# A change to a kernel

A Trainium2 kernel in raw Bass. Each change is traced through the code before it is run; then its result is given, and at the end why.

## The inputs

From the reference program:

~~~python
kernel_name = 'mk_decoder_preln_d4_seqx_r8_af9fd2'
~~~

The reference program's inputs, by name, type and shape:

~~~text
x: float32 [4, 256, 128]
ctx_768: float32 [4, 1601, 96]
mask_BxS_bf1: bool [4, 256]
mask_BxS2_bf1: bool [4, 1601]
L0_attn_Wq: float32 [128, 128]
L0_attn_Wk: float32 [128, 128]
L0_attn_Wv: float32 [128, 128]
L0_attn_Wo: float32 [128, 128]
L0_attn_ln_g: float32 [128]
L0_attn_ln_b: float32 [128]
L0_attn_head_scales: float32 [8]
L0_attn_head_dirs: float32 [8, 3]
L0_xattn_Wq: float32 [128, 1024]
L0_xattn_Wk: float32 [96, 1024]
L0_xattn_Wv: float32 [96, 1024]
L0_xattn_Wout: float32 [1024, 128]
L0_xattn_bout: float32 [128]
L0_ffn_w1: float32 [512, 128]
L0_ffn_b1: float32 [512]
L0_ffn_w2: float32 [128, 512]
L0_ffn_b2: float32 [128]
L1_attn_W_qkv: float32 [384, 128]
L1_attn_W_out: float32 [128, 128]
L1_xattn_Wq: float32 [128, 128]
L1_xattn_bq: float32 [128]
L1_xattn_Wk: float32 [96, 128]
L1_xattn_bk: float32 [128]
L1_xattn_Wv: float32 [96, 128]
L1_xattn_bv: float32 [128]
L1_xattn_Wo: float32 [128, 128]
L1_xattn_bo: float32 [128]
L1_ffn_gate_w: float32 [16, 128]
L1_ffn_w1: float32 [16, 128, 512]
L1_ffn_w2: float32 [16, 512, 128]
L2_attn_Wq1: float32 [128, 128]
L2_attn_Wq2: float32 [128, 128]
L2_attn_Wk1: float32 [128, 128]
L2_attn_Wk2: float32 [128, 128]
L2_attn_Wv: float32 [128, 256]
L2_attn_Wc: float32 [256, 128]
L2_attn_lq1: float32 [16, 8]
L2_attn_lk1: float32 [16, 8]
L2_attn_lq2: float32 [16, 8]
L2_attn_lk2: float32 [16, 8]
L2_xattn_Wq: float32 [128, 128]
L2_xattn_Wk: float32 [96, 128]
L2_xattn_Wv: float32 [96, 128]
L2_xattn_W_film_in: float32 [128, 256]
L2_xattn_b_film_in: float32 [256]
L2_xattn_W_film_out: float32 [128, 256]
L2_xattn_b_film_out: float32 [256]
L2_xattn_g_norm_in: float32 [128]
L2_xattn_b_norm_in: float32 [128]
L2_xattn_g_norm_out: float32 [128]
L2_xattn_b_norm_out: float32 [128]
L2_xattn_g_ffn: float32 [128]
L2_xattn_b_ffn: float32 [128]
L2_xattn_W1: float32 [128, 512]
L2_xattn_b1: float32 [512]
L2_xattn_W2: float32 [512, 128]
L2_xattn_b2: float32 [128]
L2_xattn_log_dt: float32 [128]
L2_xattn_A_re: float32 [128, 64]
L2_xattn_A_im: float32 [128, 64]
L2_xattn_C_re: float32 [128, 64]
L2_xattn_C_im: float32 [128, 64]
L2_xattn_D_skip: float32 [128]
L2_xattn_mod_gate: float32 []
L2_ffn_conv_w: float32 [128, 128, 3]
L2_ffn_conv_b: float32 [128]
L2_ffn_wqkv: float32 [384, 128]
L2_ffn_bqkv: float32 [384]
L2_ffn_wo: float32 [128, 128]
L2_ffn_bo: float32 [128]
L2_ffn_ln1_g: float32 [128]
L2_ffn_ln1_b: float32 [128]
L2_ffn_gate_w: float32 [128, 8]
L2_ffn_gate_b: float32 [8]
L2_ffn_w1: float32 [8, 128, 512]
L2_ffn_b1: float32 [8, 512]
L2_ffn_w2: float32 [8, 512, 128]
L2_ffn_b2: float32 [8, 128]
L2_ffn_ln2_g: float32 [128]
L2_ffn_ln2_b: float32 [128]
L3_attn_ln1_w: float32 [128]
L3_attn_ln1_b: float32 [128]
L3_attn_ln2_w: float32 [128]
L3_attn_ln2_b: float32 [128]
L3_attn_modr_w1: float32 [128, 32]
L3_attn_modr_b1: float32 [32]
L3_attn_modr_w2: float32 [32, 1]
L3_attn_modr_b2: float32 [1]
L3_attn_m_in_w: float32 [128, 512]
L3_attn_m_conv_w: float32 [256, 4]
L3_attn_m_conv_b: float32 [256]
L3_attn_m_xproj_w: float32 [256, 33]
L3_attn_m_out_w: float32 [256, 128]
L3_attn_moe_r_w: float32 [128, 8]
L3_attn_moe_r_b: float32 [8]
L3_attn_moe_w1: float32 [8, 128, 512]
L3_attn_moe_b1: float32 [8, 512]
L3_attn_moe_w2: float32 [8, 512, 128]
L3_attn_moe_b2: float32 [8, 128]
L3_xattn_W_d2v: float32 [128, 96]
L3_xattn_b_d2v: float32 [128]
L3_xattn_W_img: float32 [128, 128]
L3_xattn_b_img: float32 [128]
L3_xattn_W_txt: float32 [128, 128]
L3_xattn_b_txt: float32 [128]
L3_xattn_W_att0: float32 [64, 128]
L3_xattn_b_att0: float32 [64]
L3_xattn_W_att1: float32 [64, 128]
L3_xattn_b_att1: float32 [64]
L3_xattn_W_f1: float32 [512, 256]
L3_xattn_b_f1: float32 [512]
L3_xattn_W_f2: float32 [128, 512]
L3_xattn_b_f2: float32 [128]
L3_ffn_ln1_g: float32 [128]
L3_ffn_ln1_b: float32 [128]
L3_ffn_ln2_g: float32 [128]
L3_ffn_ln2_b: float32 [128]
L3_ffn_Wq: float32 [128, 128]
L3_ffn_bq: float32 [128]
L3_ffn_Wk: float32 [128, 128]
L3_ffn_bk: float32 [128]
L3_ffn_Wv: float32 [128, 128]
L3_ffn_bv: float32 [128]
L3_ffn_Wo: float32 [128, 128]
L3_ffn_bo: float32 [128]
L3_ffn_Wr: float32 [128, 8]
L3_ffn_br: float32 [8]
L3_ffn_e_w1: float32 [8, 128, 512]
L3_ffn_e_b1: float32 [8, 512]
L3_ffn_e_w2: float32 [8, 512, 128]
L3_ffn_e_b2: float32 [8, 128]
~~~

## The kernel

This version passes the check below. Parts that the changes do not touch are left out, as marked.

~~~python
from contextlib import ExitStack, contextmanager
import concourse.bass as bass
import numpy as np
from concourse import mybir
F32 = mybir.dt.float32
BF16 = mybir.dt.bfloat16
U8 = mybir.dt.uint8
I32 = mybir.dt.int32
ALU = mybir.AluOpType
ACT = mybir.ActivationFunctionType
X = mybir.AxisListType.X
RADD = bass.bass_isa.ReduceOp.add
RMAX = bass.bass_isa.ReduceOp.max
P = 128
B, S, C = 4, 256, 128
TILES = B * S // P
TPB = S // P
N = B * S
# ... lines 19 to 29 left out
        self.banks = [[ctx.enter_context(nc.semaphore(f"bank{b}_signal{i}")) for i in range(SIGNALS)]
                      for b in range(2)]
# ... lines 32 to 36 left out
        self.identb = self.sb("identity_bf16", [P, P], BF16)
        self.future = self.sb("future_keys", [P, P], BF16)
# ... lines 39 to 50 left out
        self.ps = ctx.enter_context(nc.psum_tensor("banks", [P, 8, 512], F32))
# ... lines 52 to 60 left out
            def _(pool):
                pool.sem_clear(other)
# ... lines 63 to 73 left out
        self.engine, self.done, self.n = engine, done, 0
# ... lines 75 to 83 left out
def begin(k, first):
    with k.stage() as (block, signal):
# ... lines 86 to 88 left out
        def _(sp):
            sp.dma_start(k.x[:], k.dram["x"]).then_inc(loaded, 16)
            if first:
                k.weights.load(sp, first)
            sp.wait_ge(loaded, 16)
        @block.gpsimd
        def _(pool):
            step = Steps(pool, made)
            step.start(pool.memset(k.ident[:], 0.0))
            step.start(pool.memset(k.identb[:], 0.0))
            step.start(pool.memset(k.future[:], 0.0))
# ... lines 100 to 103 left out
            for m in (k.ident, k.identb):
                step.start(pool.affine_select(out=m[:], in_=m[:], compare_op=ALU.not_equal, fill=1.0, base=0,
                                              pattern=[[-1, P]], channel_multiplier=1))
            step.start(pool.affine_select(out=k.future[:], in_=k.future[:], compare_op=ALU.is_ge, fill=MASKED,
                                          base=0, pattern=[[-1, P]], channel_multiplier=1))
            step.start(pool.affine_select(out=k.keep[:], in_=k.keep[:], compare_op=ALU.is_ge, fill=0.0,
                                          base=0, pattern=[[1, P]], channel_multiplier=-1))
            step.start(pool.iota(k.count[:], [[1, P]], base=1, channel_multiplier=0, allow_small_or_imprecise_dtypes=True))
            step.start(pool.iota(k.number[:], [[1, 1]], base=1, channel_multiplier=1, allow_small_or_imprecise_dtypes=True))
        @block.vector
        def _(dve):
            if k.context_ahead:
                dve.memset(k.context_ahead.rows1[:, :, CD:CD + OVER], 0.0)
                dve.memset(k.context_ahead.rows1[:, :, CD + OVER:], 1.0)
                dve.memset(k.context_ahead.tail[0:CD], 0.0)
                dve.memset(k.context_ahead.tail[CD:CW], 1.0)
            dve.wait_ge(made, marks)
            dve.tensor_reduce(k.row31[:], k.ident[:, 31::32], X, ALU.add)
def refine_root(dve, step, root, value, work):
    step(dve.tensor_tensor(work, value, root, ALU.mult))
    step(dve.tensor_tensor(work, work, root, ALU.mult))
    step(dve.tensor_scalar(work, work, -0.5, 1.5, ALU.mult, ALU.add))
    step(dve.tensor_tensor(root, root, work, ALU.mult))
def normalise(k, src, dst, eps=1e-5, gain=None, shift=None):
    with k.stage() as (block, signal):
        own, var_ready, sd_ready = signal(), signal(), signal()
        @block.scalar
        def _(act):
            act.wait_ge(var_ready, 1)
            act.activation(k.sd[:], k.ve[:], ACT.Sqrt).then_inc(sd_ready, 1)
        @block.vector
        def _(dve):
            step = Steps(dve, own)
            for t in range(TILES):
                step.start(dve.bn_stats(k.stats[:, t, :], src[:, t, :]))
            step.settle()
            for t in range(TILES):
# ... lines 141 to 157 left out
        def _(pe):
            for t in range(TILES):
                pe.transpose(k.ps[:, t // 4, (t % 4) * P:(t % 4 + 1) * P], src[:, t, :], k.ident[:]).then_inc(turned, 1)
# ... lines 161 to 170 left out
def normalise_columns(k, src, rows, dstT, gain=None, shift=None, column_gain=None, column_shift=None, eps=1e-5, values=None, tiles=TILES):
# ... lines 172 to 175 left out
    with k.stage() as (block, signal):
        own, var_ready, sd_ready, scaled_by_dve, scaled_by_act, rooted, turned, cleared = (signal() for _ in range(8))
        @block.gpsimd
        def _(pool):
            if values:
                values.clear(pool, cleared)
# ... lines 182 to 235 left out
def linear_columns(k, jobs, values=None, tiles=TILES):
    items = [(j, half) for j in jobs for half in range(tiles // 4)]
    with k.stage() as (block, signal):
        product, by_act, by_dve, cleared = signal(), signal(), signal(), signal()
        @block.gpsimd
        def _(pool):
            if values:
                values.clear(pool, cleared)
# ... lines 244 to 279 left out
def linear_rows(k, parts, write, width, first=None, tiles=TILES):
    with k.stage() as (block, signal):
        product, own = signal(), signal()
        @block.tensor
        def _(pe):
            for t in range(tiles):
                o = k.ps[:, t, 0:width]
                for i, (src, w) in enumerate(parts):
                    mm = pe.matmul(o, src[:, t * P:(t + 1) * P], w, start=i == 0, stop=i == len(parts) - 1)
                mm.then_inc(product, 1)
        @block.vector
        def _(dve):
            step = Steps(dve, own)
            if first:
                first(dve, step)
# ... lines 295 to 298 left out
    def write(dve, step, t, product):
        dve.tensor_tensor(k.x[:, t, :], k.x[:, t, :], product, ALU.add)
    return write
def self_attention(k, ctx_name, qT, kT, v, y, heads, dv, causal=True):
    groups = heads // 4
    if causal:
        units = [(b, g, ((0, 0, 1), (1, P, 2))) for b in range(B) for g in range(groups)]
        width = 3 * P
    else:
        units = [(b, g, ((it, 0, TPB),)) for b in range(B) for g in range(groups) for it in range(TPB)]
        width = TPB * P
    spare = slice(width, width + P)
    turn_bank = 6 if causal else 0
    pairs = ((6, 2), (4, 0)) if causal else ()
    exponentials = len(pairs) or 1
    BOTH = groups * P
    with ExitStack() as ctx:
        low = k.sb(ctx_name + "_minus_max", [P, 2, 2, P], ctx=ctx)
        qs = k.sb(ctx_name + "_q_shifted", [P, 2, TPB * P], ctx=ctx)
        probs = k.sb(ctx_name + "_probs", [P, 2, 4, width], ctx=ctx)
        yT = k.sb(ctx_name + "_y_columns", [P, TILES, groups, P], ctx=ctx)
        rden = k.sb(ctx_name + "_reciprocal_sums", [P, TILES, heads], ctx=ctx)
        with k.stage() as (block, signal):
            scanned, reduced, turned, shifted, scored, exped, summed, copied, upright, recip, normed, cleared = (signal() for _ in range(12))
            seen = [sum(len(u[2]) for u in units[:n + 1]) for n in range(len(units))]
            def row(h):
                return slice(32 * h, 32 * h + 32)
            def queries(u, it):
                b, g, _ = units[u]
                return qT[:, g, b * S + it * P:b * S + (it + 1) * P]
            def keys(u, j, count=1):
                b, g, _ = units[u]
                return kT[:, g, b * S + j * P:b * S + (j + count) * P]
            def diagonals(bank):
                return k.ps[:, bank, 0:width].rearrange("p (c j) -> p c j", j=P)[:, 0:3:2, :]
            def twice(a):
                return a[:, None, :].broadcast_to([P, 2, P])
            @block.tensor
            def _(pe):
                def scan(u):
                    if u:
                        if causal:
                            pe.wait_ge(reduced, seen[u - 1])
                        else:
                            pe.wait_ge(shifted, u)
                    if causal:
                        for h in range(4):
                            pe.matmul(diagonals(h), k.identb[:], twice(k.future), start=True, stop=False)
                        for it, at, _ in units[u][2]:
                            for h in range(4):
                                pe.matmul(k.ps[:, h, 2 * it * P:(2 * it + 1) * P], queries(u, it)[row(h)], keys(u, it)[row(h)],
                                          start=False, stop=it == 1)
                        for h in range(4):
                            mm = pe.matmul(k.ps[:, h, P:2 * P], queries(u, 1)[row(h)], keys(u, 0)[row(h)], start=True, stop=True)
                    else:
                        (it, _, _), = units[u][2]
                        for h in range(4):
                            mm = pe.matmul(k.ps[:, h, 0:width], queries(u, it)[row(h)], keys(u, 0, TPB)[row(h)], start=True, stop=True)
                    mm.then_inc(scanned, 1)
                def score(u):
                    pe.wait_ge(shifted, u + 1)
                    if causal:
                        for h in (2, 3, 0, 1):
                            if h == 0 and u:
                                pe.wait_ge(copied, u)
                            pe.matmul(diagonals(4 + h), k.future[:], twice(k.identb), start=True, stop=False)
                    elif u:
                        pe.wait_ge(copied, u)
                    if causal:
                        for it, at, _ in units[u][2]:
                            for h in range(4):
                                pe.matmul(k.ps[:, 4 + h, 2 * it * P:(2 * it + 1) * P], keys(u, it)[row(h)],
                                          qs[row(h), u % 2, it * P:(it + 1) * P], start=False, stop=it == 1)
                        for h in range(4):
                            mm = pe.matmul(k.ps[:, 4 + h, P:2 * P], keys(u, 0)[row(h)], qs[row(h), u % 2, P:2 * P], start=True, stop=True)
                    else:
                        for j in range(TPB):
                            for h in range(4):
                                mm = pe.matmul(k.ps[:, 4 + h, j * P:(j + 1) * P], keys(u, j)[row(h)], qs[row(h), u % 2, 0:P],
                                               start=True, stop=True)
                    mm.then_inc(scored, 1)
                def turn(u):
                    pe.wait_ge(reduced, seen[u])
                    if u and causal:
                        pe.wait_ge(exped, 2 * u - 1)
                    for s in range(len(units[u][2])):
                        mm = pe.transpose(k.ps[:, turn_bank + s, spare], low[:, u % 2, s, :], k.ident[:])
                    mm.then_inc(turned, 1)
                def values(u):
                    b, g, segments = units[u]
                    pe.wait_ge(exped, exponentials * (u + 1))
                    for s, (it, at, count) in enumerate(segments):
                        for j in range(count):
                            for h in range(4):
                                mm = pe.matmul(k.ps[row(h), 4 + s, spare], v[:, b * TPB + j, 4 * g + h, :],
                                               probs[:, u % 2, h, at + j * P:at + (j + 1) * P], start=j == 0, stop=j == count - 1)
                    mm.then_inc(summed, 1)
                scan(0)
                turn(0)
                if causal:
                    scan(1)
                for u in range(len(units)):
                    if not causal and u + 1 < len(units):
                        scan(u + 1)
                    score(u)
                    if causal and u + 2 < len(units):
                        scan(u + 2)
                    if u + 1 < len(units):
                        turn(u + 1)
                    values(u)
                pe.wait_ge(copied, len(units))
                for t in range(TILES):
                    for g in range(groups):
                        mm = pe.transpose(k.ps[:, t, g * P:(g + 1) * P], yT[:, t, g, :], k.ident[:])
                    mm.then_inc(upright, 1)
            @block.scalar
            def _(act):
                for u, (b, g, segments) in enumerate(units):
                    act.wait_ge(scored, u + 1)
                    if u >= 2:
                        act.wait_ge(summed, u - 1)
                    for bank, h in pairs:
                        act.activation(probs[:, u % 2, h:h + 2], k.ps[:, bank:bank + 2, 0:width], ACT.Exp).then_inc(exped, 1)
                    if not causal:
                        act.activation(probs[:, u % 2], k.ps[:, 4:8, 0:width], ACT.Exp).then_inc(exped, 1)
                    act.wait_ge(summed, u + 1)
                    first, n = b * TPB + segments[0][0], len(segments)
                    act.copy(yT[:, first:first + n, g, :], k.ps[:, 4:4 + n, spare]).then_inc(copied, 1)
            @block.vector
            def _(dve):
                dve.memset(low[:], 0.0).then_inc(cleared, 1)
                dve.wait_ge(cleared, 1)
                def reduce(u):
                    dve.wait_ge(scanned, u + 1)
                    if u >= 2:
                        dve.wait_ge(turned, u - 1)
                    for s, (it, at, count) in enumerate(units[u][2]):
                        dve.tensor_reduce(low[:, u % 2, s, 31::32], k.ps[:, 0:4, at:at + count * P], X, ALU.max,
                                          negate=True).then_inc(reduced, 1)
                def shift(u):
                    b, g, segments = units[u]
                    dve.wait_ge(turned, u + 1)
                    if u >= 2:
                        dve.wait_ge(scored, u - 1)
                    n = len(segments)
                    it = segments[0][0]
                    dve.tensor_tensor(qs[:, u % 2, 0:n * P].rearrange("p (s j) -> p s j", j=P),
                                      qT[:, g, b * S + it * P:b * S + (it + n) * P].rearrange("p (s j) -> p s j", j=P),
                                      k.ps[:, turn_bank:turn_bank + n, spare], ALU.add).then_inc(shifted, 1)
                reduce(0)
                for u in range(len(units)):
                    shift(u)
                    if u + 1 < len(units):
# ... lines 452 to 475 left out
    return (pad_heads(np.tile(t, (1, 4)).astype(np.float32), d, 1).T for t in (cos, sin))
# ... lines 477 to 556 left out
def layer0_attention(k):
    H, d, G = 8, 16, 2
    with ExitStack() as ctx:
# ... lines 560 to 569 left out
        values = ValueRows(v, d)
# ... lines 571 to 597 left out
            def _(pool):
                values.clear(pool, cleared)
# ... lines 600 to 609 left out
            def _(act):
                for n, (name, g, half) in enumerate(items):
                    if name == "q":
                        act.wait_ge(joined, n + 1)
                        o = slice(half * HALF, (half + 1) * HALF)
                        act.mul(q[:, g, o], plain[:, g, o], scale)
# ... lines 616 to 637 left out
        def _(dve):
            dve.tensor_tensor(k.x[:], k.x[:], rows[:], ALU.add)
class ValueRows:
# ... lines 641 to 650 left out
    def fill(self, k, parts, heads, row=None):
# ... lines 652 to 659 left out
def layer2_attention(k):
    H, d, G = 16, 8, 4
    LAMBDA = 0.8 - 0.6 * float(np.exp(-0.3))
    with ExitStack() as ctx:
# ... lines 664 to 669 left out
        yT = k.sb("L2_yT", [P, 2, N], ctx=ctx)
# ... lines 671 to 673 left out
        values = ValueRows(v, 2 * d)
        normalise_columns(k, k.x, k.z, k.zT, values=values)
# ... lines 676 to 683 left out
            def _(act):
                act.wait_ge(sums, 1)
                act.activation(ls[:, 0:2, :], ls[:, 0:2, :], ACT.Exp).then_inc(exps, 1)
                act.wait_ge(var_ready, 1)
                act.activation(st[:, 2, :], st[:, 1, :], ACT.Sqrt).then_inc(sd_ready, 1)
# ... lines 689 to 724 left out
    both = [("T", i) for i in items] + [("rows", r) for r in rows]
# ... lines 726 to 754 left out
        def _(act):
            for n in range(1, len(both), 2):
                take(act, n).then_inc(by_act, 1)
        @block.vector
        def _(dve):
            for n in range(0, len(both), 2):
                take(dve, n).then_inc(by_dve, 1)
# ... lines 762 to 792 left out
        def _(dve):
            step = Steps(dve, own)
            for a, high, low in pairs:
                step(dve.tensor_copy(high, a))
                dve.tensor_tensor(low, a, high, ALU.subtract)
def height(j):
    return min(P, ALL - j * P)
def attend_all_places(k, thirds, rows1, fold_q, fold_v, tail, bufs):
    ring, top, folded_top, greatest, q1, q_thirds, first, yT, gap, recip, over = bufs
    with k.stage() as (block, signal):
        scored, copied, shifted, exped, summed = (signal() for _ in range(5))
# ... lines 804 to 819 left out
        def _(pe):
# ... lines 821 to 827 left out
            def score(s):
# ... lines 829 to 831 left out
                if s:
                    pe.wait_ge(copied, 2 * s)
# ... lines 834 to 840 left out
            def values(s):
# ... lines 842 to 849 left out
                mm.then_inc(summed, 1)
# ... lines 851 to 876 left out
        def _(act):
            def query(n):
# ... lines 879 to 883 left out
                act.copy(over[OVER_ROWS, n % 3, :], k.ps[OVER_ROWS, 7, :]).then_inc(query_placed, 1)
                act.copy(q1[:], k.ps[0:CD, 7, :]).then_inc(query_placed, 1)
            def exponentials(s):
# ... lines 887 to 889 left out
            def take(s):
                js = GROUP[s][1]
                for p in range(2):
                    act.wait_ge(scored, 2 * s + p + 1)
                    if s >= RING:
                        act.wait_ge(summed, s - RING + 1)
                    pair = js[2 * p:2 * p + 2]
                    r = height(pair[-1])
                    act.copy(ring[0:r, s % RING, 2 * p:2 * p + len(pair), :], k.ps[0:r, 2 * p:2 * p + len(pair), :]).then_inc(copied, 1)
# ... lines 899 to 914 left out
        def _(dve):
# ... lines 916 to 922 left out
            def maximum(s, p):
# ... lines 924 to 927 left out
                dve.wait_ge(copied, 2 * s + p + 1)
# ... lines 929 to 960 left out
            def evacuate(n):
                dve.wait_ge(summed, LAST[2 * n] + 1)
                dve.wait_ge(weighed, 2 * n + 2)
                dve.tensor_tensor(first[:], k.ps[0:CW, 4, :], gap[:], ALU.mult).then_inc(evacuated, 1)
                dve.wait_ge(evacuated, n + 1)
                dve.tensor_copy(first[OVER_ROWS], over[OVER_ROWS, n % 3, :]).then_inc(over_in, 1)
            def combine(n):
                dve.wait_ge(summed, LAST[2 * n + 1] + 1)
# ... lines 969 to 971 left out
                dve.tensor_tensor(yT[:], first[:], k.ps[0:CW, 5, :], ALU.add).then_inc(combined, 1)
# ... lines 973 to 975 left out
            def add(n):
# ... lines 977 to 980 left out
                for a in range(4):
                    row = k.x[:, 4 * (n % 2) + a, :]
# ... lines 983 to 1022 left out
        def _(sp):
            if not a.begun:
                a.load(k, sp)
            if "L0_ffn" in k.weights.layers:
                k.weights.load(sp, "L0_ffn")
# ... lines 1028 to 1103 left out
            def _(dve):
                dve.tensor_tensor(k.x[:], k.x[:], a.bout[:, None, :].broadcast_to([P, TILES, P]), ALU.add)
# ... lines 1106 to 1109 left out
        def _(dve):
            for t in tiles:
                dve.memset(t[:], 0.0)
# ... lines 1113 to 1115 left out
ITEMS = [(it, c, h) for it in range(TPB) for c in range(4) for h in range(4)]
# ... lines 1117 to 1140 left out
def attend_clipped(k, w, qT, context, c_sum, marks, limit, pick, y, arrived, bufs):
    d, H, G = 8, 16, 4
    k_rows, kT, v, probs, floor, mx, nm, low, qs, yT, rden = bufs
    U = len(X_UNITS)
    with k.stage() as (block, signal):
        scanned, reduced, gathered, clamped, turned, shifted = (signal() for _ in range(6))
        filled, taken, clipped, summed, copied, spread_keys, cleared = (signal() for _ in range(7))
        summed_context, upright, recip, normed = (signal() for _ in range(4))
        def row(h):
            return slice(32 * h, 32 * h + 32)
# ... lines 1151 to 1153 left out
        def _(sp):
# ... lines 1155 to 1160 left out
            def load(b):
                sp.wait_ge(taken, SLOT[("values", b - 2)] + 1)
# ... lines 1163 to 1171 left out
        def _(pe):
            def scan(m):
# ... lines 1174 to 1181 left out
                for i, item in enumerate(BURSTS[burst]):
                    it, c, h = ITEMS[item]
# ... lines 1184 to 1191 left out
            def fill(slot):
# ... lines 1193 to 1215 left out
            def values(p):
                for i, n in enumerate(PAIRS[p]):
# ... lines 1218 to 1220 left out
                    if j == 0:
                        pe.wait_ge(taken, SLOT[("values", b)] + 1)
                        if u:
                            pe.wait_ge(copied, u)
# ... lines 1225 to 1227 left out
                mm.then_inc(summed, 1)
# ... lines 1229 to 1249 left out
            pe.wait_ge(copied, U)
# ... lines 1251 to 1255 left out
        def _(act):
            def take(slot):
# ... lines 1258 to 1263 left out
                elif kind == "values":
                    if at == 1:
                        act.wait_ge(cleared, 4)
                    if at >= 2:
                        act.wait_ge(summed, PAIR[JT * G * (at - 1) - 1] + 1)
                    full = JT - 1
                    act.copy(v[:, at % 2, 0:full, :, 0:d], k.ps[:, 3:7, :].rearrange("p a (j h e) -> p (a j) h e", h=H, e=d)[:, 0:full])
                    act.copy(v[0:JLAST, at % 2, full, :, 0:d], k.ps[0:JLAST, 6, 0:P].rearrange("p (h e) -> p h e", h=H)).then_inc(taken, 1)
# ... lines 1272 to 1275 left out
                else:
                    r, m = height(PAIRS[at][0] % JT), len(PAIRS[at])
                    if at >= 2:
                        act.wait_ge(summed, at - 1)
# ... lines 1280 to 1282 left out
            def copy(u):
                b, g = X_UNITS[u]
                act.wait_ge(summed, PAIR[JT * (u + 1) - 1] + 1)
                act.copy(yT[:, TPB * b:TPB * (b + 1), g, :], k.ps[:, 7, 0:S].rearrange("p (t j) -> p t j", t=TPB)).then_inc(copied, 1)
# ... lines 1287 to 1296 left out
        def _(pool):
            pool.tensor_copy(kT[:, 1, 0:2].rearrange("p g n -> p (g n)"), k.row31[:].broadcast_to([P, 2 * CTX])).then_inc(cleared, 1)
            pool.tensor_copy(kT[:, 1, 2:4].rearrange("p g n -> p (g n)"), k.row31[:].broadcast_to([P, 2 * CTX])).then_inc(cleared, 1)
            pool.memset(v[:, 1], 0.0).then_inc(cleared, 1)
            pool.wait_ge(cleared, 3)
            pool.memset(v[:, 1, :, :, d:d + 1], 1.0).then_inc(cleared, 1)
# ... lines 1303 to 1357 left out
def layer1_context(k):
    H, d, G = 16, 8, 4
    with ExitStack() as ctx:
# ... lines 1361 to 1369 left out
        U = len(PAIRS)
# ... lines 1371 to 1378 left out
        probs = k.sb("L1x_probs", [P, 2, 2, 4 * S], ctx=ctx)
# ... lines 1380 to 1387 left out
            def _(sp):
                for b in range(2):
                    sp.dma_start(context[:, b, :], k.dram["context"][b]).then_inc(arrived[b], 16)
            @block.vector
            def _(dve):
                dve.memset(limit[:], -CLAMP)
                dve.memset(low[:], 0.0)
                dve.memset(marks[:], 0.0)
                dve.tensor_copy(pick[:], k.row31[:].broadcast_to([P, P]))
            @block.gpsimd
            def _(pool):
                pool.memset(v[:, 0], 0.0).then_inc(cleared, 1)
                pool.wait_ge(cleared, 1)
                pool.memset(v[:, 0, :, :, d:d + 1], 1.0)
            @block.scalar
            def _(act):
                act.copy(kT[:, 0].rearrange("p g n -> p (g n)"), k.row31[:].broadcast_to([P, G * CTX]))
# ... lines 1405 to 1437 left out
            def _(dve):
                dve.tensor_tensor(k.x[:], k.x[:], w["bo"][:, None, :].broadcast_to([P, TILES, P]), ALU.add)
# ... lines 1440 to 1456 left out
        def _(pe):
            for n in range(len(layers)):
                pe.wait_ge(parts, n + 1)
                pe.matmul(k.ps[:, 0, n:n + 1], k.ones[:], layers[n][1][:, 1:2], start=True, stop=True).then_inc(whole, 1)
# ... lines 1461 to 1480 left out
def row_scales(dve, step, small, ms, root, width):
    dve.tensor_scalar(small[:, 0, :], small[:, 0, :], 1.0 / width, 1e-5, ALU.mult, ALU.add).then_inc(ms, 1)
    dve.wait_ge(root, 1)
# ... lines 1484 to 1490 left out
def quantise_rows(k, a, q, width, small, square, scale):
    with k.stage() as (block, signal):
        own, squared, ms, root = signal(), signal(), signal(), signal()
        @block.scalar
        def _(act):
            for t in range(TILES):
                act.activation(square[:, 0:width], a[:, t, :], ACT.Square, accum_out=small[:, 0, t:t + 1]).then_inc(squared, 1)
                act.wait_ge(squared, t + 1)
            act.wait_ge(ms, 1)
            act.activation(small[:, 1, :], small[:, 0, :], ACT.Sqrt).then_inc(root, 1)
# ... lines 1501 to 1529 left out
def ternary_layers(k, w, qT, t1, t2, h, hq, small, square, s2):
    F = 4
    down = small[:, 4:8]
    with k.stage() as (block, signal):
        product, biased, active, squared, greatest, own, ms, root = (signal() for _ in range(8))
# ... lines 1535 to 1557 left out
        def _(act):
# ... lines 1559 to 1566 left out
            act.activation(down[:, 1, :], down[:, 0, :], ACT.Sqrt).then_inc(root, 1)
            for t in range(0, TILES, 2):
                act.wait_ge(turned, t + 1)
                act.copy(columns(t), bank(t)).then_inc(by_act, 1)
# ... lines 1571 to 1613 left out
        def _(act):
            act.activation(dst[:], src[:], func)
def elu_plus_one(k, a, low, own_rows, scale):
    first, second = a
    with k.stage() as (block, signal):
        lowered, exped, risen = signal(), signal(), signal()
        parts = [(t, g) for g in range(4) for t in (first, second)]
        @block.scalar
        def _(act):
            for n, (t, g) in enumerate(parts):
                act.wait_ge(lowered, n + 1)
                act.activation(low[:, n, :], low[:, n, :], ACT.Exp).then_inc(exped, 1)
# ... lines 1626 to 1635 left out
def linear_attention(k, qT, kT, v, y, blocks, heads, d, bufs):
    weights, yT, den, rden = bufs
    groups = heads // 4
    units = [(b, g) for b in range(B) for g in range(groups)]
    blocks_of = ((0, 0, 0), (1, 0, 1), (1, 1, 2))
    spare = slice(3 * P, 4 * P)
    with k.stage() as (block, signal):
        scored, masked, summed, copied, upright, floored, recip, normed = (signal() for _ in range(8))
        def row(h):
            return slice(32 * h, 32 * h + 32)
        @block.tensor
        def _(pe):
            def score(u):
                b, g = units[u]
                if u >= 2:
                    pe.wait_ge(masked, u - 1)
                    pe.wait_ge(copied, u - 1)
# ... lines 1653 to 1657 left out
            def values(u):
                b, g = units[u]
                pe.wait_ge(masked, u + 1)
# ... lines 1661 to 1664 left out
                mm.then_inc(summed, 1)
# ... lines 1666 to 1670 left out
            pe.wait_ge(copied, len(units))
# ... lines 1672 to 1676 left out
        def _(act):
            for u, (b, g) in enumerate(units):
                act.wait_ge(summed, u + 1)
                act.copy(yT[:, b * TPB:(b + 1) * TPB, g, :], k.ps[:, 4 * (u % 2):4 * (u % 2) + TPB, spare]).then_inc(copied, 1)
        @block.vector
        def _(dve):
            for u, (b, g) in enumerate(units):
                dve.wait_ge(scored, u + 1)
                if u >= 2:
                    dve.wait_ge(summed, u - 1)
                dve.tensor_tensor(weights[:, u % 2], k.ps[:, 4 * (u % 2):4 * (u % 2) + 4, 0:3 * P],
                                  blocks[:, None, :].broadcast_to([P, 4, 3 * P]), ALU.mult).then_inc(masked, 1)
# ... lines 1689 to 1696 left out
def layer1_attention(k):
    H, d, G = 16, 8, 4
    with ExitStack() as ctx:
# ... lines 1700 to 1710 left out
            def _(dve):
                dve.memset(blocks[:, P:2 * P], 1.0)
                dve.tensor_copy(blocks[:, 0:P], k.keep[:])
                dve.tensor_copy(blocks[:, 2 * P:3 * P], k.keep[:])
        normalise_columns(k, k.x, k.z, k.zT)
        values = ValueRows(v, d)
# ... lines 1717 to 1724 left out
def first_greatest(dve, step, a, onehot, best, places, E, tiles=TILES):
# ... lines 1726 to 1730 left out
def one_hot(dve, step, a, onehot, best, key, places, E, tiles=TILES):
# ... lines 1732 to 1743 left out
def experts(k, name, a, xT, gates, acc, b1, func, beside, tiles=TILES):
    E, w = a.E, a.w
    U = 3
    halves = tiles // 4
    with ExitStack() as ctx:
        hT = k.sb(name + "_hidden", [P, 2, 4, tiles * P], ctx=ctx)
        with k.stage() as (block, signal):
# ... lines 1751 to 1753 left out
            def _(sp):
                a.load(sp, range(a.EARLY, E))
            @block.tensor
            def _(pe):
                other = beside.tensor(pe)
                def first(e, half):
# ... lines 1760 to 1815 left out
            def _(pool):
                beside.gpsimd(pool)
# ... lines 1818 to 1849 left out
            def _(sp):
                sp.dma_start(self.big[0:CD, :].rearrange("c (b n) -> c b n", b=B), k.dram["context"].rearrange("b c n -> c b n")).then_inc(self.here, 16)
                sp.dma_start(w[:], k.dram["L3_xattn_weights"]).then_inc(self.here, 16)
                sp.dma_start(r[:], k.dram["L3_xattn_rows"].broadcast_to([P, length])).then_inc(self.here, 16)
            @block.gpsimd
            def _(pool):
                pool.memset(self.magnitude[:], 0.0)
                pool.memset(self.greatest[:], 0.0)
# ... lines 1858 to 1905 left out
        step(dve.scalar_tensor_tensor(out=out[:], in0=w, scalar=self.a.half[0:r, 0, n:n + 1], in1=out[:], op0=ALU.is_gt, op1=ALU.subtract))
# ... lines 1907 to 1935 left out
        a, step = self.a, Steps(dve, self.own)
# ... lines 1937 to 2022 left out
        a, step = self.a, Steps(dve, self.own)
# ... lines 2024 to 2060 left out
            def _(pe):
                for t in range(tiles):
                    pe.transpose(k.ps[0:E, t // 4, (t % 4) * P:(t % 4 + 1) * P], gates[:, t, :], k.ident[:]).then_inc(turned, 1)
            @block.vector
            def _(dve):
                for half in range(tiles // 4):
                    dve.wait_ge(turned, 4 * (half + 1))
                    dve.tensor_copy(gT[:, half * 512:(half + 1) * 512], k.ps[0:E, half, :])
# ... lines 2069 to 2072 left out
def layer1_ffn(k):
# ... lines 2074 to 2078 left out
    with ExitStack() as ctx:
        ew = ExpertWeights(k, "L1f", E, ctx)
        w = k.weights.use("L1_ffn")
        logits, onehot, probs, gates = (k.sb("L1f_" + n, [P, TILES, E], ctx=ctx) for n in ("logits", "onehot", "probs", "gates"))
# ... lines 2083 to 2111 left out
        with k.stage() as (block, signal):
# ... lines 2113 to 2115 left out
            def _(act):
                act.copy(zb[:, 0], k.z[:]).then_inc(cut, 1)
                act.wait_ge(exponents, 1)
                act.activation(probs[:], probs[:], ACT.Exp).then_inc(exped, 1)
# ... lines 2120 to 2136 left out
            def _(dve):
# ... lines 2138 to 2140 left out
                dve.tensor_tensor(probs[:], logits[:], best[:, :, None].broadcast_to(wide), ALU.subtract).then_inc(exponents, 1)
# ... lines 2142 to 2155 left out
def run_slots(k, E, capacity, PIECES, experts_ahead, bufs):
    ew, here = experts_ahead.w, experts_ahead.here
    numbers, own_slot, slot, gate, into, back, slot_row, xs, hT, ys, rest, zeros, zb = bufs
    with k.stage() as (block, signal):
        rowed, row_here, put, filled, taken, hidden, activated, product, kept, backed, own, gathered, cut = (signal() for _ in range(13))
        @block.sync
        def _(sp):
            experts_ahead.load(sp, range(E))
# ... lines 2164 to 2166 left out
        def _(pe):
            def fill(n):
# ... lines 2169 to 2175 left out
            def first(e):
# ... lines 2177 to 2218 left out
        def _(act):
            def take(n):
                c, m = PIECES[n]
                act.wait_ge(filled, n + 1)
                act.copy(xs[:, c:c + m], k.ps[:, n, 0:m]).then_inc(taken, 1)
# ... lines 2224 to 2316 left out
def copy_product(dst, row=None):
# ... lines 2318 to 2323 left out
def add_row(dst, row):
    def first(dve, step):
# ... lines 2326 to 2335 left out
        def _(dve):
            dve.tensor_scalar(out[:], column, factor, None, ALU.mult)
    return out
def softmax_experts(dve, step, act_sems, logits, best, den, E, tiles=TILES):
    ready, exped = act_sems
# ... lines 2341 to 2347 left out
def layer2_ffn(k):
    H, d, G, E = 16, 8, 4, 8
    k.image_ahead = image = ImageAhead(k)
    with ExitStack() as ctx:
# ... lines 2352 to 2358 left out
        with ExitStack() as inner:
# ... lines 2360 to 2367 left out
                def _(dve):
                    dve.memset(zp[:, :, 0:1], 0.0)
                    dve.memset(zp[:, :, S + 1:S + 2], 0.0)
                    dve.tensor_copy(zp[:, :, 1:S + 1], k.zT[:].rearrange("p (b s) -> p b s", b=B))
# ... lines 2372 to 2381 left out
                def _(dve):
                    for half in range(2):
                        dve.wait_ge(product, half + 1)
                        dve.tensor_scalar(k.zT[:, half * 512:(half + 1) * 512], k.ps[:, half, :], w["conv_b"], None, ALU.add)
            to_rows(k, k.zT[:], x1)
            values = ValueRows(v, d)
# ... lines 2388 to 2398 left out
            def _(sp):
                ew.load(sp, range(ew.EARLY))
            @block.scalar
            def _(act):
                act.wait_ge(ready, 1)
                act.activation(gates[:], gates[:], ACT.Exp).then_inc(exped, 1)
            @block.vector
            def _(dve):
                softmax_experts(dve, Steps(dve, own), (ready, exped), gates[:], best[:], den[:], E)
# ... lines 2408 to 2410 left out
            def _(sp):
                sp.wait_ge(image.here, 48)
# ... lines 2413 to 2415 left out
            def _(dve):
                dve.tensor_tensor(acc[:], acc[:], x1[:], ALU.add)
        normalise(k, acc, acc, gain=w["ln2_g"], shift=w["ln2_b"])
        accumulate(k, acc)
def layer3_ffn(k):
    H, d, G, E = 16, 8, 4, 8
    with ExitStack() as ctx:
# ... lines 2423 to 2431 left out
        with ExitStack() as inner:
# ... lines 2433 to 2437 left out
            values = ValueRows(v, d)
# ... lines 2439 to 2450 left out
            def _(sp):
                ew.load(sp, range(ew.EARLY))
            @block.scalar
            def _(act):
                act.wait_ge(ready, 1)
                act.activation(gates[:], gates[:], ACT.Exp).then_inc(exped, 1)
# ... lines 2457 to 2473 left out
def layer3_attention(k):
# ... lines 2475 to 2478 left out
    with ExitStack() as ctx:
# ... lines 2480 to 2491 left out
        before = k.sb("L3a_before", [P, TPB, S], ctx=ctx)
# ... lines 2493 to 2500 left out
        gates, probs, hot = (k.sb("L3a_" + n, [P, B, E], ctx=ctx) for n in ("gates", "probs", "hot"))
# ... lines 2502 to 2519 left out
        with k.stage() as (block, signal):
            own = signal()
            @block.vector
            def _(dve):
                step = Steps(dve, own)
                for t in range(TILES):
                    row = sB[:, (t // TPB) * S:(t // TPB + 1) * S]
# ... lines 2527 to 2582 left out
            def _(dve):
                for f in range(2):
                    dve.tensor_scalar(u[:, f, :], u[:, f, :], w["conv"][:, f:f + 1], w["conv_b"][:, f:f + 1], ALU.mult, ALU.add)
            @block.scalar
            def _(act):
                act.activation(u[:, 2:4, :], u[:, 2:4, :], ACT.Silu)
# ... lines 2589 to 2592 left out
            def _(dve):
                step = Steps(dve, own)
                step(dve.tensor_reduce(factor[:], sp[:, :, 16:32], X, ALU.add))
                step(dve.tensor_tensor(factor[:], factor[:], sp[:, :, 32], ALU.mult))
                dve.tensor_tensor(u[:, 0:2, :], u[:, 0:2, :], u[:, 2:4, :], ALU.mult)
# ... lines 2598 to 2603 left out
        with k.stage() as (block, signal):
# ... lines 2605 to 2607 left out
            def _(sp):
                ew.load(sp, range(ew.EARLY))
            @block.scalar
            def _(act):
                act.wait_ge(ready, 1)
                act.activation(probs[:], probs[:], ACT.Exp).then_inc(exped, 1)
# ... lines 2614 to 2632 left out
            def _(pe):
                for t in range(TILES):
                    pe.wait_ge(changed, t // TPB + 1)
                    pe.matmul(k.ps[:, t // 4, (t % 4) * P:(t % 4 + 1) * P], back[:, t, :], tok[:, t // TPB, :], start=True, stop=True).then_inc(returned, 1)
# ... lines 2637 to 2650 left out
        def _(dve):
            dve.tensor_copy(wide[:], values[:, :, None].broadcast_to([P, TILES, P]))
# ... lines 2653 to 2668 left out
def twice(a):
    return np.concatenate([a.T, a.T], 0)
# ... lines 2671 to 2696 left out
PLACES_UNITS = [(b, it, h) for b in range(B) for it in range(TPB) for h in range(PLACES_H)]
# ... lines 2698 to 2703 left out
def best_places(k, w, ct, c_all, hidden, scaled):
    H = PLACES_H
    units = PLACES_UNITS
    with ExitStack() as ctx:
# ... lines 2708 to 2725 left out
            def _(pool):
                for h in range(H):
                    pool.memset(qh[:, h, :], 0.0).then_inc(cleared, 1)
            @block.vector
            def _(dve):
                for h in range(0, H, 2):
                    dve.wait_ge(cleared, h + 1)
                    dve.tensor_copy(qh[32 * h:32 * h + 32, h, :], q[32 * h:32 * h + 32, 0, :])
            @block.scalar
            def _(act):
                for h in range(1, H, 2):
                    act.wait_ge(cleared, h + 1)
                    act.copy(qh[32 * h:32 * h + 32, h, :], q[32 * h:32 * h + 32, 0, :])
        project_context(k, [(w["k"], c_all[:, 0, :], kT[:, 0], None)],
                        [(c_all[:, 0, :], w["v"], lambda copy, j, rows, product: copy(v[0:rows, 0, j, :], product))])
        with k.stage() as (block, signal):
            scored, copied, topped, exped, left, weighed, taken, recip, turned, moved, summed, stored = (signal() for _ in range(12))
# ... lines 2743 to 2746 left out
            def _(pe):
# ... lines 2748 to 2760 left out
                def add(g, i):
# ... lines 2762 to 2767 left out
                    mm.then_inc(summed, 1)
# ... lines 2769 to 2781 left out
                for n, (b, it, h) in enumerate(units):
                    if n:
                        pe.wait_ge(copied, n)
# ... lines 2785 to 2797 left out
            def _(act):
                def copy(n):
# ... lines 2800 to 2803 left out
                    act.copy(sc[:, n % 2, :], k.ps[:, 0:4, :].rearrange("p a n -> p (a n)")[:, 0:CTX]).then_inc(copied, 1)
                def place(job):
                    b, what, i = job
                    act.wait_ge(projected, PLACES_JOBS.index(job) + 1)
                    if what == "k":
                        c, m = CHUNKS[i]
                        act.copy(kT[:, b % 2, c:c + m], k.ps[:, 7, 0:m]).then_inc(placed, 1)
                    else:
                        if b >= 2:
                            act.wait_ge(summed, 4 * TPB * (b - 1))
                        m, r = (4, P) if i < 3 else (1, JLAST)
                        act.copy(v[0:r, b % 2, 4 * i:4 * i + m, :], k.ps[0:r, 7, 0:m * P].rearrange("p (j n) -> p j n", j=m)).then_inc(placed, 1)
                def move(g):
                    for i in range(4):
                        n = 4 * g + i
                        act.wait_ge(turned, n + 1)
                        if n >= 2:
                            act.wait_ge(summed, n - 1)
                        r, c = (P, 512) if i < 3 else (JLAST, P)
                        act.copy(pT[0:r, i % 2, 0:c], k.ps[0:r, 4 + i % 2, 0:c]).then_inc(moved, 1)
# ... lines 2824 to 2866 left out
            def _(dve):
# ... lines 2868 to 2873 left out
                def store(g):
                    dve.wait_ge(summed, 4 * (g + 1))
                    dve.tensor_copy(ct[:, g, :], k.ps[:, 6, 0:P]).then_inc(stored, 1)
                for n in range(len(units)):
                    dve.wait_ge(copied, n + 1)
# ... lines 2879 to 2905 left out
    step(dve.scalar_tensor_tensor(out=out, in0=work, scalar=-C1, in1=angle, op0=ALU.mult, op1=ALU.add))
    step(dve.scalar_tensor_tensor(out=out, in0=work, scalar=-C2, in1=out, op0=ALU.mult, op1=ALU.add))
    step(dve.scalar_tensor_tensor(out=out, in0=work, scalar=-C3, in1=out, op0=ALU.mult, op1=ALU.add))
# ... lines 2909 to 2915 left out
    step(dve.scalar_tensor_tensor(out=x, in0=work, scalar=-HIGH_LN2, in1=x, op0=ALU.mult, op1=ALU.add))
    step(dve.scalar_tensor_tensor(out=x, in0=work, scalar=HIGH_LN2 - LN2, in1=x, op0=ALU.mult, op1=ALU.add))
# ... lines 2918 to 2923 left out
def filter_spectrum(k, w, spectrum, c_all, hidden, mask, tiles):
    full = [P, P, LOW]
    with ExitStack() as ctx:
        tables = k.sb("L2s_tables", [P, 2, HIGH // 4, FREQ], ctx=ctx)
        small = k.sb("L2s_small", [P, 14, P], ctx=ctx)
        angle, work, ev, U, V = (k.sb("L2s_" + n, full, ctx=ctx) for n in ("angle", "work", "e", "U", "V"))
# ... lines 2930 to 2935 left out
        with k.stage() as (block, signal):
# ... lines 2937 to 2939 left out
            def _(sp):
                sp.dma_start(seen[:], k.dram["context_mask"]).then_inc(masks, 16)
                sp.dma_start(mask[:], k.dram["text_mask"]).then_inc(here, 16)
                sp.dma_start(tables[:].rearrange("p a b f -> p (a b f)"), k.dram["L2s_tables"]).then_inc(here, 16)
                sp.dma_start(c_all[:], k.dram["context"].rearrange("b c n -> c b n")).then_inc(here, 16)
                sp.wait_ge(here, 48)
# ... lines 2946 to 2979 left out
            def _(dve):
# ... lines 2981 to 3001 left out
                turn_angle(step, dve, angle[:], work[:], t2[:], 0.0, 0.0).then_inc(bent, 1)
# ... lines 3003 to 3066 left out
            def _(act):
                for i in (1, 3):
                    act.wait_ge(product, i + 1)
                    for r in range(4):
                        act.copy(*spread(i, r)).then_inc(by_act, 1)
# ... lines 3072 to 3079 left out
def steer(k, w, mask, ct, z0, xin, film, shift):
    with ExitStack() as ctx:
        cT = k.sb("L2x_steer_columns", [P, N], ctx=ctx)
        with k.stage() as (block, signal):
            masked, turned, moved, gated, product, own, var_ready, sd_ready = (signal() for _ in range(8))
# ... lines 3085 to 3203 left out
        def _(pe):
            for n, (f, half) in enumerate(items):
                pe.matmul(k.ps[:, n, :], weights[:, f * P:(f + 1) * P], k.zT[:, half * 512:(half + 1) * 512],
                          start=True, stop=True).then_inc(product, 1)
        @block.scalar
        def _(act):
            for n, (f, half) in enumerate(items):
                act.wait_ge(product, n + 1)
                act.activation(h[:, f, half * 512:(half + 1) * 512], k.ps[:, n, :], ACT.Gelu, bias=bias[:, f:f + 1])
# ... lines 3213 to 3258 left out
        def _(pool):
            pool.wait_ge(mine, 1)
            pool.partition_all_reduce(scale[:, 0:1], scale[:, 1:2], P, RMAX).then_inc(all_, 1)
# ... lines 3262 to 3281 left out
        def _(dve):
            dve.tensor_tensor(out, a[:, 0:1], b[:, 0:1], ALU.mult)
def project_image(k, ints, attn, joint, biases, rows, keys, v):
    units = [(i, b) for i in range(2) for b in range(B)]
# ... lines 3286 to 3323 left out
def attend_image(k, halves, qT, keys, v, fused, bufs):
# ... lines 3325 to 3334 left out
    with k.stage() as (block, signal):
        asked, heard, scored, copied, maxed, half_folded, folded, placed = (signal() for _ in range(8))
        shifted, exped, summed, kept, upright, inverted, divided, fused_in = (signal() for _ in range(8))
# ... lines 3338 to 3479 left out
        def _(pool):
            for b in range(B):
                pool.wait_ge(folded, b + 1)
                if b >= 2:
                    pool.wait_ge(shifted, G * (b - 1))
                pool.partition_all_reduce(greatest[:, b % 2, :], folded_top[:], P, RMAX).then_inc(placed, 1)
# ... lines 3486 to 3502 left out
                def _(dve):
                    dve.memset(v[:, :, :, :, 64:65], 1.0)
                    for n in range(2):
                        dve.tensor_tensor(halves[:, n * 64:(n + 1) * 64], k.ident[:, 0:64], k.ident[:, 64:P], ALU.add)
# ... lines 3507 to 3526 left out
                def _(dve):
                    dve.tensor_copy(cat[:, 1, :].rearrange("p (b s) -> p b s", b=B), qa[:, :, None].broadcast_to([P, B, S]))
# ... lines 3529 to 3532 left out
                def _(dve):
                    dve.tensor_scalar(h[:], h[:], 0.0, None, ALU.max)
# ... lines 3535 to 3548 left out
    for slot, (_, js) in enumerate(GROUP[0:SLOTS_OF_BLOCK]):
# ... lines 3550 to 3606 left out
            def _(sp):
                sp.dma_start(out, k.x[:]).then_inc(stored, 16)
                sp.wait_ge(stored, 16)
# ... lines 3610 to 3620 left out
~~~

## The check

Each version is built for the chip and then run in the instruction-level simulator with its race detector on. The run must end, and the outputs must be finite and agree with the reference within bounds. A version can fail by a data race, a semaphore race, a deadlock, NaN or inf, wrong values, a read of memory that it has not written, or a refusal by the build. The simulator fills memory that was never written with NaN and refuses most reads of bytes that still belong to an earlier tile.

## Change 1, to the kernel above

~~~diff
--- before.py
+++ after.py
@@ -310,7 +310,6 @@
     spare = slice(width, width + P)
     turn_bank = 6 if causal else 0
     pairs = ((6, 2), (4, 0)) if causal else ()
-    exponentials = len(pairs) or 1
     BOTH = groups * P
     with ExitStack() as ctx:
         low = k.sb(ctx_name + "_minus_max", [P, 2, 2, P], ctx=ctx)
@@ -320,6 +319,7 @@
         rden = k.sb(ctx_name + "_reciprocal_sums", [P, TILES, heads], ctx=ctx)
         with k.stage() as (block, signal):
             scanned, reduced, turned, shifted, scored, exped, summed, copied, upright, recip, normed, cleared = (signal() for _ in range(12))
+            masked = signal()
             seen = [sum(len(u[2]) for u in units[:n + 1]) for n in range(len(units))]
             def row(h):
                 return slice(32 * h, 32 * h + 32)
@@ -329,6 +329,8 @@
             def keys(u, j, count=1):
                 b, g, _ = units[u]
                 return kT[:, g, b * S + j * P:b * S + (j + count) * P]
+            def lower_blocks(u, h):
+                return probs[:, u % 2, h, :].rearrange("p (c j) -> p c j", j=P)[:, 0:3:2, :]
             def diagonals(bank):
                 return k.ps[:, bank, 0:width].rearrange("p (c j) -> p c j", j=P)[:, 0:3:2, :]
             def twice(a):
@@ -358,20 +360,19 @@
                 def score(u):
                     pe.wait_ge(shifted, u + 1)
                     if causal:
-                        for h in (2, 3, 0, 1):
-                            if h == 0 and u:
-                                pe.wait_ge(copied, u)
-                            pe.matmul(diagonals(4 + h), k.future[:], twice(k.identb), start=True, stop=False)
-                    elif u:
-                        pe.wait_ge(copied, u)
-                    if causal:
+                        if u:
+                            pe.wait_ge(exped, 2 * u)
+                        if u >= 2:
+                            pe.wait_ge(copied, u - 1)
                         for it, at, _ in units[u][2]:
                             for h in range(4):
                                 pe.matmul(k.ps[:, 4 + h, 2 * it * P:(2 * it + 1) * P], keys(u, it)[row(h)],
-                                          qs[row(h), u % 2, it * P:(it + 1) * P], start=False, stop=it == 1)
+                                          qs[row(h), u % 2, it * P:(it + 1) * P], start=True, stop=True)
                         for h in range(4):
                             mm = pe.matmul(k.ps[:, 4 + h, P:2 * P], keys(u, 0)[row(h)], qs[row(h), u % 2, P:2 * P], start=True, stop=True)
                     else:
+                        if u:
+                            pe.wait_ge(copied, u)
                         for j in range(TPB):
                             for h in range(4):
                                 mm = pe.matmul(k.ps[:, 4 + h, j * P:(j + 1) * P], keys(u, j)[row(h)], qs[row(h), u % 2, 0:P],
@@ -386,7 +387,11 @@
                     mm.then_inc(turned, 1)
                 def values(u):
                     b, g, segments = units[u]
-                    pe.wait_ge(exped, exponentials * (u + 1))
+                    if causal:
+                        pe.wait_ge(masked, 4 * (u + 1))
+                        pe.wait_ge(exped, 2 * min(u + 2, len(units)))
+                    else:
+                        pe.wait_ge(exped, u + 1)
                     for s, (it, at, count) in enumerate(segments):
                         for j in range(count):
                             for h in range(4):
@@ -405,7 +410,12 @@
                         scan(u + 2)
                     if u + 1 < len(units):
                         turn(u + 1)
-                    values(u)
+                    if not causal:
+                        values(u)
+                    elif u:
+                        values(u - 1)
+                if causal:
+                    values(len(units) - 1)
                 pe.wait_ge(copied, len(units))
                 for t in range(TILES):
                     for g in range(groups):
@@ -413,7 +423,12 @@
                     mm.then_inc(upright, 1)
             @block.scalar
             def _(act):
-                for u, (b, g, segments) in enumerate(units):
+                def copy(u):
+                    b, g, segments = units[u]
+                    act.wait_ge(summed, u + 1)
+                    first, n = b * TPB + segments[0][0], len(segments)
+                    act.copy(yT[:, first:first + n, g, :], k.ps[:, 4:4 + n, spare]).then_inc(copied, 1)
+                for u in range(len(units)):
                     act.wait_ge(scored, u + 1)
                     if u >= 2:
                         act.wait_ge(summed, u - 1)
@@ -421,9 +436,21 @@
                         act.activation(probs[:, u % 2, h:h + 2], k.ps[:, bank:bank + 2, 0:width], ACT.Exp).then_inc(exped, 1)
                     if not causal:
                         act.activation(probs[:, u % 2], k.ps[:, 4:8, 0:width], ACT.Exp).then_inc(exped, 1)
-                    act.wait_ge(summed, u + 1)
-                    first, n = b * TPB + segments[0][0], len(segments)
-                    act.copy(yT[:, first:first + n, g, :], k.ps[:, 4:4 + n, spare]).then_inc(copied, 1)
+                        copy(u)
+                    elif u:
+                        copy(u - 1)
+                if causal:
+                    copy(len(units) - 1)
+            if causal:
+                @block.gpsimd
+                def _(pool):
+                    for u in range(len(units)):
+                        for i, (_, h) in enumerate(pairs):
+                            pool.wait_ge(exped, 2 * u + i + 1)
+                            for head in range(h, h + 2):
+                                lower = lower_blocks(u, head)
+                                pool.affine_select(out=lower, in_=lower, compare_op=ALU.is_ge, fill=0.0, base=0,
+                                                   pattern=[[0, 2], [1, P]], channel_multiplier=-1).then_inc(masked, 1)
             @block.vector
             def _(dve):
                 dve.memset(low[:], 0.0).then_inc(cleared, 1)
~~~

### Trace

1. The hunks in order:
 - `exponentials` is removed.
 - `masked` is added, a thirteenth signal of the stage.
 - `lower_blocks(u, h)` gives blocks 0 and 2 of `probs[:, u % 2, h]`.
 - `score` loses the mask matmuls into banks 4 to 7. It gains waits on `exped` 2u and `copied` u-1, and its diagonals become `start=True, stop=True`.
 - `values` waits on `masked` and on a later `exped`.
 - The PE loop runs `values` one unit behind, with one more call after the loop.
 - ACT gets `copy(u)`, also one unit behind, with one call after the loop.
 - Pool gets four `affine_select` per unit, in place on `probs`.

2. Names and count. `exponentials` was used only in the `values` wait, which is replaced. Is a thirteenth signal too many? `attend_clipped` takes 6 + 7 + 4 = 17 from the same source, so the number fits. A stage may define a gpsimd block, as `normalise_columns` does.

3. Mask geometry. Scores have keys on partitions and queries on columns. Block 0 is keys 0 by queries 0, block 1 is keys 0 by queries 1, and block 2 is keys 1 by queries 1. `lower_blocks` takes `0:3:2`, the two diagonals. The pattern `[[0, 2], [1, P]]` with `channel_multiplier=-1` gives j - p and keeps j >= p, which is query not before key. The fill is 0.0, a select, so a large exponential in a masked place is replaced rather than multiplied. `values` reads at + j*P: block 0 for segment 0, and blocks 1 and 2 for segment 1. The values agree with the former mask.

4. Legality of the Pool operand. `probs` comes from `k.sb`, so it lies in SBUF. The Trainium skill's PSUM page forbids PSUM to GpSimd, and no PSUM operand appears here. Partitions come from dim 0 with two free dims behind it. The select is in place on the same partitions, so each Q7 core touches only its own 16.

5. Does the unmasked exponent overflow? The row maximum comes from `scan`, still masked by `k.future`, so a future score may exceed it. Overflow needs an excess near 88, which nothing in normalised inputs suggests, and such a place is overwritten by 0.0 before `values`.

6. Exponentials against masks. Unit 0: the first `exped` (1) is banks 6 and 7, heads 2 and 3. Pool waits 2*0 + 0 + 1 = 1 and masks heads 2, 3. At 2 it masks heads 0, 1, so `masked` reaches 4. `values(0)` waits `masked` 4 and `exped` 2*min(2, len) = 4. For a middle unit 3: `masked` 16, `exped` 10. Reads of `probs` follow the masks.

7. Reuse of `probs[u % 2]`. ACT's exp(2) waits `summed` 1, which is `values(0)`, which itself waited on `masked` 4. Both Pool's and PE's uses of slot 0 are closed by `act.wait_ge(summed, u - 1)`.

8. PE order for the first trips:
 - scan(0), turn(0), scan(1), score(0), scan(2), turn(1);
 - score(1), scan(3), turn(2), values(0);
 - score(2), scan(4), turn(3), values(1).

 Is there a cycle? score(1) needs `exped` 2, which needs `scored` 1. values(0) needs `exped` 4, which needs `scored` 2, already issued. score(2) needs `copied` 1, from copy(0), which follows exp(1) and needs `summed` 1 from values(0). exp(2) needs `scored` 3 and `summed` 1. Every wait points backwards, so there is no hang.

9. Banks 4 to 7 under `score(u)`. exp(u-1) has finished by `pe.wait_ge(exped, 2 * u)`. The last copy issued from banks 4 and 5 is copy(u-2), closed by `copied` u-1. DVE's read of banks 6, 7 in shift(u) is closed by `shifted` u+1. `start=True` clears has_written bits over the bank, but the spare sums of `values` are finished groups by then. Each diagonal is a single matmul, so no partial sum is lost.

10. Banks 6 and 7 under `turn(u+1)`: `pe.wait_ge(exped, 2 * u + 1)` orders it after exp(u) on those banks. exp(u) on banks 4, 5 may go on, in different banks. DVE's shift(u+1) then reads 6, 7 while PE may write 4, 5 in `values(u-1)`. The banks differ.

11. Banks 4 and 5, spare columns, under `values`. Does ACT still read the spare when the next `values` writes it? values(u-1) inside the loop comes after score(u), which waited `copied` u-1, meaning copy(u-2) is done. values(1) in trip 2 follows `copied` 1; values(2) in trip 3 follows `copied` 2. These are safe.

12. The tail. Take groups = 2, so len(units) = 8. Trip u = 7 runs score(7), waiting `copied` 6 (copy(5) done), no scan, no turn, then values(6), which brings `summed` to 7. After the loop comes `values(len(units) - 1)` = values(7), with no score between. Its waits are `masked` 32 and `exped` 2*min(9, 8) = 16. ACT runs exp(7), then copy(6), which waits `summed` 7 and reads `k.ps[:, 4:6, spare]`, then copy(7).

13. Does `exped` 16 or `masked` 32 imply copy(6) is done? `exped` 16 comes from exp(7), which precedes copy(6) on ACT. `masked` 32 comes from Pool after `exped` 16. Neither depends on copy(6). `copied` 7 is awaited nowhere before values(7); the next `copied` wait is `pe.wait_ge(copied, len(units))`, after it. So values(7) writes `k.ps[row(h), 4 + s, spare]` for s = 0, 1, the very bytes copy(6) reads, with nothing ordering them. If `masked` 32 is already met when values(6) ends, PE goes straight on while ACT has just begun the copy. Even if Pool is slow, only timing separates them. The Trainium skill's PSUM page says that a TensorE write and a ScalarE read of one bank and quadrant at the same time is a collision.

14. The remaining places. `summed` is raised only by PE and `copied` only by ACT; the waits are >= counts of one producer, so there is no semaphore race. The closing transposes wait `copied` 8, after every copy and exponential. The DVE lines 452 to 475 are partly left out, and the verdict does not rest on them.

15. Weighing. The steady loop is ordered, the mask is correct and no cycle exists. The one fault is at the end of each causal attention: values(len-1) overwrites the spare columns of banks 4, 5 while copy(len-2) is unordered against it. A race detector working from order should report it on any schedule, before a comparison of outputs. The forecast is a data race on PSUM.

Verdict before the run: it fails with a data race (chance of passing: 5 in 100).

### Result

The version failed with a data race.

~~~text
PsumBankConflict: PSUM bank conflict (core 0): Activation READ(banks) and the earlier PE WRITE(banks) both use PSUM bank 4, partitions 0-31, and nothing orders them: the earlier instruction is PE instruction #365 and engine Activation is only synchronized with PE instructions through #364.
Prior Instruction I-896 :  PE Matmult wait:S[bank0_signal5]>=16 out=[dt.float32@banks_set+2432:[[4096, 32], [1, 128]]] in=[dt.float32@L0a_probs_set+1536:[[3072, 128], [1, 128]], dt.float32@L0_v_set+1664:[[2048, 128], [1, 32]]] start_tensor_calc=True stop_tensor_calc=True tile_size=(128, 32) tile_position=(0, 0) 
Current Instruction I-970 : ACT TensorCopy wait:S[bank0_signal6]>=7 out=[dt.float32@L0a_y_columns_set+1536:[[2048, 128], [256, 2], [1, 128]]] in=[dt.float32@banks_set+2432:[[4096, 128], [512, 2], [1, 128]]]  update:S[bank0_signal7]++1
~~~

## Trying a fix

Steps 12 and 13 found this fault. PE instruction #365, I-896, waits `exped` 16 on bank0_signal5 and is the first matmul of `values(7)`; I-970, waiting `summed` 7 on bank0_signal6, is `copy(6)`. The last call must wait for `copied` 7.

~~~diff
--- before.py
+++ after.py
@@ -416,4 +416,5 @@
                         values(u - 1)
                 if causal:
+                    pe.wait_ge(copied, len(units) - 1)
                     values(len(units) - 1)
                 pe.wait_ge(copied, len(units))
~~~

With eight units PE waits for `copied` 7 before `values(7)`, so `copy(6)` has finished reading the spare columns. That copy needs only `summed` 7 from `values(6)`, already issued, so no cycle arises. No signal or buffer is added, and the count follows `len(units)`. The remaining risk is a later fault that the stopped run hid, such as one in the last mask or the outputs; the traced order makes passing likely. Chance of passing: 90 in 100.

The patched version produced NaN or inf.

~~~text
NonfiniteError: dt.float32@banks_set+3072:[[4096, 128], [512, 2], [1, 384]]_acted has 777 nonfinite elements, 0.7904052734375%
~~~

### A second try, on top of the first

The reported race is gone, and a fault it hid shows. `banks_set+3072` is the start of bank 6 (6 * 512), and `[512, 2], [1, 384]` is the pair of banks 6 and 7 that the causal Exp reads: 777 of 128 * 2 * 384 = 98304 results, 0.79%, are not finite. The removed `k.future` matmuls kept future scores low, while `scan` still takes its maximum over allowed keys only, so step 5 is wrong: some future score exceeds it by about 88 or more. Pool's later select cannot undo a non-finite Exp result. The message names no layer. A maximum over all keys could underflow the allowed ones, so the exponent must be capped instead: exp(min(x, 0)) alters no allowed score beyond rounding. Relu of -x, then Exp of its negative, does it on ACT and keeps the mask on Pool.

~~~diff
--- before.py
+++ after.py
@@ -320,5 +320,5 @@
         with k.stage() as (block, signal):
             scanned, reduced, turned, shifted, scored, exped, summed, copied, upright, recip, normed, cleared = (signal() for _ in range(12))
-            masked = signal()
+            masked, capped = signal(), signal()
             seen = [sum(len(u[2]) for u in units[:n + 1]) for n in range(len(units))]
             def row(h):
@@ -434,6 +434,8 @@
                     if u >= 2:
                         act.wait_ge(summed, u - 1)
-                    for bank, h in pairs:
-                        act.activation(probs[:, u % 2, h:h + 2], k.ps[:, bank:bank + 2, 0:width], ACT.Exp).then_inc(exped, 1)
+                    for i, (bank, h) in enumerate(pairs):
+                        act.activation(probs[:, u % 2, h:h + 2], k.ps[:, bank:bank + 2, 0:width], ACT.Relu, scale=-1.0).then_inc(capped, 1)
+                        act.wait_ge(capped, 2 * u + i + 1)
+                        act.activation(probs[:, u % 2, h:h + 2], probs[:, u % 2, h:h + 2], ACT.Exp, scale=-1.0).then_inc(exped, 1)
                     if not causal:
                         act.activation(probs[:, u % 2], k.ps[:, 4:8, 0:width], ACT.Exp).then_inc(exped, 1)
~~~

Every exponent is now at most 0, so each result lies between 0 and 1 and Pool overwrites the future ones. `capped` orders Relu before the in-place Exp, and `exped` still comes after both, so the waits of PE and Pool cover the bank reads too. Fourteen signals stay below the seventeen of `attend_clipped`. Risks are the build's handling of Relu with a scale and a further hidden fault in later layers; neither looks likely. Chance of passing: 84 in 100.

The patched version passed the check.

The pass confirms that ordering `copy(6)` before the last `values` and capping the exponent suffice together; the patched version was not run on a chip. The race is cured, the overflow no longer happens, and Pool keeps the mask. The patches add one wait before the last `values` and a second ACT pass for each pair of banks. "Pool's later select cannot undo" is false: it writes 0.0 before `values` reads, but the check stops at Exp, so the rule that the cap meets is the check's. "needs only `summed` 7" omits `scored` 8, through exp(7).

## Why change 1 failed

The deciding rule is in the first message and in the Trainium skill's PSUM page: a TensorE write and a ScalarE read of one bank and quadrant must be ordered. Before the change `score(u)` waited `copied` u ahead of `values(u)`, so each sum followed the copy before it. Inside the changed loop `pe.wait_ge(copied, u - 1)` in `score(u)` did the same; the call after the loop had no such wait.

On a chip an overlap raises a collision and can spoil the read. Pool's last masks may delay PE enough to avoid it, but nothing guarantees that (not run).

The second fault has another rule, one of the check: it refuses an activation result that is not finite where it is written, even if a later instruction replaces it. Before the change the `k.future` matmuls lowered the future scores ahead of Exp. A select after Exp comes too late for the check.

The trace in hindsight. The forecast was right for the first fault, and steps 12 and 13 decided it. Step 5 is false where it finds nothing to suggest an overflow: an unmasked exponent did overflow, in a run that got past the conflict, and the overwriting by 0.0, which it states rightly, did not save the version. So step 15 is false where it calls the tail the one fault. Step 3 argued only about the value left after the select, and that holds. The patched version passed with the mask geometry and the steady loop's order unchanged.

To carry over. When a PE stage is moved one unit behind in a software pipeline, check the call after the loop separately: a wait carried by the next unit's `score` is missing there, and the PSUM columns that ACT still copies need their own ordering. When a mask is moved behind Exp and a non-finite intermediate is refused, bound the exponent of the masked places as well: a maximum taken over allowed keys does not.
